# A change to a kernel

A Trainium2 kernel in Tile for eight cores. Each change is traced through the code before it is run; then its result is given, and at the end why.

## The inputs

From the reference program:

~~~python
kernel_name = 'mk_adaln_d1_jaxref_r8_ce9e51'
~~~

The reference program's inputs, by name, type and shape, before any split over the cores:

~~~text
L0_attn_x: bfloat16 [8, 512, 128]
L0_attn_W_in: bfloat16 [256, 128]
L0_attn_W_state: bfloat16 [128, 128]
L0_attn_W_dt: bfloat16 [128, 128]
L0_attn_b_dt: bfloat16 [128]
L0_attn_A_log: bfloat16 [128]
L0_attn_W_C: bfloat16 [128, 128]
L0_attn_D: bfloat16 [128]
L0_attn_W_out: bfloat16 [128, 128]
L0_ffn_Wq: bfloat16 [128, 128]
L0_ffn_bq: bfloat16 [128]
L0_ffn_Wk: bfloat16 [128, 128]
L0_ffn_bk: bfloat16 [128]
L0_ffn_Wv: bfloat16 [128, 128]
L0_ffn_bv: bfloat16 [128]
L0_ffn_Wo: bfloat16 [128, 128]
L0_ffn_bo: bfloat16 [128]
L0_ffn_Wg: bfloat16 [128, 8]
L0_ffn_bg: bfloat16 [8]
L0_ffn_W1: bfloat16 [8, 128, 512]
L0_ffn_b1: bfloat16 [8, 512]
L0_ffn_W2: bfloat16 [8, 512, 128]
L0_ffn_b2: bfloat16 [8, 128]
L0_ffn_g1: bfloat16 [128]
L0_ffn_be1: bfloat16 [128]
L0_ffn_g2: bfloat16 [128]
L0_ffn_be2: bfloat16 [128]
L0_c: bfloat16 [8, 128]
L0_wmod: bfloat16 [128, 768]
~~~

## The kernel

This version passes the check below.

~~~python
import numpy as np
import ml_dtypes
from concourse import mybir
import concourse.bass as bass
BF = mybir.dt.bfloat16
F32 = mybir.dt.float32
I32 = mybir.dt.int32
AX = mybir.AxisListType
ACT = mybir.ActivationFunctionType
ALU = mybir.AluOpType
PE_, ACT_, DVE_ = mybir.EngineType.PE, mybir.EngineType.Activation, mybir.EngineType.DVE
PSUM = bass.MemoryType.PSUM
def input_shard_spec():
    all8 = ("core_a", "core_b", "hbm")
    return {"L0_attn_x": (all8, None, None), "L0_c": (all8, None)}
def _consts():
    ident = np.eye(128, dtype=np.float32)
    hm = (np.arange(128)[:, None] % 32 // 8 == np.arange(4)[None, :]).astype(np.float32)
    sw = np.eye(128, dtype=np.float32)[np.arange(128) ^ 4]
    h16 = (np.arange(128)[:, None] // 8 == np.arange(16)[None, :]).astype(np.float32)
    last = (np.arange(128) == 127).astype(np.float32)[:, None]
    c1 = np.eye(128, dtype=np.float32)
    c1[127, :] = -1.0
    c1[:, 127] = 0.0
    c = np.arange(512)
    tok = (c // 256) * 256 + 2 * (c % 128) + (c % 256) // 128
    i = np.arange(128) % 8
    inv = (1.0 / 10000.0 ** (np.arange(0, 8, 2, dtype=np.float32) / 8)).astype(np.float32)
    ang = tok[None, :].astype(np.float32) * inv[i % 4][:, None]
    cos = np.cos(ang)
    sin = np.sin(ang) * np.where(i < 4, -1.0, 1.0)[:, None]
    guard = np.concatenate([h16 @ h16.T, np.ones((128, 128)), h16], axis=1)
    return (
        guard.astype(ml_dtypes.bfloat16),
        np.concatenate([ident, hm, 1.0 - last, last, c1, sw], axis=1).astype(ml_dtypes.bfloat16),
        np.stack([cos, sin], axis=1).reshape(128, 1024).astype(ml_dtypes.bfloat16),
    )
def kernel(tc, ins, outs):
    nc = tc.nc
    out = outs[0]
    I = ins
    EPS = 1e-5
    SAFE = 75.0
    SPMAX = float(np.log(np.expm1(10.0)))
    c_guard, c_small, c_rope = _consts()
    d_guard = nc.inline_tensor(c_guard, name="cst_guard")
    d_small = nc.inline_tensor(c_small, name="cst_small")
    d_rope = nc.inline_tensor(c_rope, name="cst_rope")
    with (
        tc.sbuf_pool(name="w", bufs=1) as wp,
        tc.sbuf_pool(name="pp", bufs=14) as pp,
        tc.sbuf_pool(name="hp", bufs=3) as hp,
        tc.psum_pool(name="big", bufs=3) as big,
        tc.psum_pool(name="av", bufs=1) as avp,
        tc.psum_pool(name="ms", bufs=1) as ms,
    ):
        def W(shape, dt, name):
            return wp.tile(shape, dt, name=name)
        def chain(shape, dt, name, h):
            return (avp, ms)[h].tile(shape, dt, name=name, tag=("av", "m")[h])
        x_sb = W([128, 2, 2, 128], BF, "x_sb")
        xv = I["L0_attn_x"][0].rearrange("(h p t) d -> p h t d", h=2, p=128)
        cs = W([128, 390], BF, "cs")
        win = W([128, 2, 128], BF, "win")
        wraw = W([128, 3, 128], BF, "wraw")
        wout = W([128, 128], BF, "wout")
        wmod = W([128, 768], BF, "wmod")
        rows = [W([3, 128], BF, "rowsA"), W([4, 128], BF, "rowsB"), W([4, 128], BF, "rowsC")]
        ccol = W([128, 1], BF, "ccol")
        nc.sync.dma_start(x_sb[:, 0], xv[:, 0])
        nc.scalar.dma_start(ccol[:], I["L0_c"][:, :].rearrange("o d -> d o"))
        nc.scalar.dma_start(cs[:], d_small[:, :])
        nc.scalar.preload_act_table_set("natural_log_exp_and_others")
        nc.sync.dma_start(wmod[:], I["L0_wmod"][:, :])
        nc.sync.dma_start(wraw[:, 1], I["L0_attn_W_dt"][:, :])
        nc.sync.dma_start(win[:, 0], I["L0_attn_W_in"][0:128, :])
        nc.sync.dma_start(wraw[:, 0], I["L0_attn_W_state"][:, :])
        nc.sync.dma_start(win[:, 1], I["L0_attn_W_in"][128:256, :])
        nc.sync.dma_start(x_sb[:, 1], xv[:, 1])
        RN = [
            ["L0_attn_b_dt", "L0_attn_A_log", "L0_attn_D"],
            ["L0_ffn_bq", "L0_ffn_bk", "L0_ffn_bv", "L0_ffn_bo"],
            ["L0_ffn_g1", "L0_ffn_be1", "L0_ffn_g2", "L0_ffn_be2"],
        ]
        for k in (0, 2, 1):
            tile_, names = rows[k], RN[k]
            for r, nme in enumerate(names):
                nc.gpsimd.dma_start(tile_[r : r + 1, :], I[nme][:].unsqueeze(0))
        nc.sync.dma_start(wraw[:, 2], I["L0_attn_W_C"][:, :])
        nc.sync.dma_start(wout[:], I["L0_attn_W_out"][:, :])
        wqk = W([128, 2, 128], BF, "wqk")
        nc.sync.dma_start(wqk[:, 1], I["L0_ffn_Wk"][:, :])
        nc.sync.dma_start(wqk[:, 0], I["L0_ffn_Wq"][:, :])
        rope = W([128, 2, 512], BF, "rope")
        nc.sync.dma_start(rope[:], d_rope[:, :].rearrange("p (a b) -> p a b", a=2))
        wv = W([128, 128], BF, "wv")
        nc.sync.dma_start(wv[:], I["L0_ffn_Wv"][:, :])
        wo = W([128, 128], BF, "wo")
        nc.sync.dma_start(wo[:], I["L0_ffn_Wo"][:, :])
        wg = W([128, 8], BF, "wg")
        nc.sync.dma_start(wg[:], I["L0_ffn_Wg"][:, :])
        b2 = W([128, 128], BF, "b2")
        b1p = W([128, 8, 512], BF, "b1p")
        bgp = W([128, 8], BF, "bgp")
        nc.gpsimd.memset(b2[:], 0.0)
        nc.gpsimd.memset(bgp[:], 0.0)
        w1 = W([128, 8, 512], BF, "w1")
        w2 = W([128, 8, 4, 128], BF, "w2")
        for q in range(2):
            nc.sync.dma_start(w1[:, 4 * q : 4 * q + 4], I["L0_ffn_W1"][4 * q : 4 * q + 4].rearrange("e d f -> d e f"))
        for q in range(2):
            nc.sync.dma_start(w2[:, 4 * q : 4 * q + 4], I["L0_ffn_W2"][4 * q : 4 * q + 4].rearrange("e (c p) d -> p e c d", p=128))
        ident = cs[:, 0:128]
        eps_t = W([128, 1], F32, "eps_t")
        nc.vector.memset(eps_t[:], EPS)
        mhalf = W([128, 2], F32, "mhalf")
        nc.vector.memset(mhalf[:], -0.5)
        nc.vector.memset(b1p[:, 0:7], 0.0)
        nc.gpsimd.memset(b1p[:, 7], 0.0)
        def ln_mv(src_aps, nm):
            n = len(src_aps)
            st = W([128, n, 6], F32, nm + "_st")
            mv = W([128, n, 2], F32, nm + "_mv")
            for t, s in enumerate(src_aps):
                nc.vector.bn_stats(st[:, t], s)
            for t in range(n):
                nc.vector.bn_aggr(mv[:, t], st[:, t])
            return mv
        def ln_rstd_act(mv, nm):
            n = mv.shape[1]
            r = W([128, n], F32, nm + "_r")
            lv = W([128, n], F32, nm + "_lv")
            nc.scalar.activation(lv[:], mv[:, :, 1], ACT.Ln, bias=eps_t[:])
            nc.scalar.activation(r[:], lv[:], ACT.Exp, scale=-0.5)
            return r
        def ln_rstd_pool(mv, nm):
            n = mv.shape[1]
            r = W([128, n], F32, nm + "_r")
            lv = W([128, n], F32, nm + "_lv")
            nc.vector.tensor_scalar(lv[:], mv[:, :, 1], EPS, None, ALU.add)
            nc.gpsimd.tensor_tensor(r[:], lv[:], mhalf[:, 0:n], ALU.pow)
            return r
        def ln_stats(src_aps, nm, pool_pow):
            mv = ln_mv(src_aps, nm)
            return mv, (ln_rstd_pool if pool_pow else ln_rstd_act)(mv, nm)
        def clampg(dst, src, n, nm):
            a = W([128, n], F32, nm + "_a")
            nc.vector.scalar_tensor_tensor(a[:], src, -1.0, src, ALU.mult, ALU.max)
            s = W([128, n], F32, nm + "_s")
            nc.vector.tensor_scalar(s[:], src, 0.0, 2.0, ALU.is_ge, ALU.mult)
            nc.vector.tensor_scalar(s[:], s[:], -1.0, None, ALU.add)
            nc.vector.scalar_tensor_tensor(dst, a[:], 0.25, s[:], ALU.max, ALU.mult)
        hT = W([128, 4, 128], BF, "hT")
        h2T = W([128, 4, 128], BF, "h2T")
        qT = W([128, 512], BF, "qT")
        kT = W([128, 512], BF, "kT")
        x2 = W([128, 4, 128], F32, "x2")
        hs = W([128, 512], BF, "hs")
        KM = [W([128, 4, 256], BF, f"KM{h}") for h in range(2)]
        vaug = W([128, 4, 16, 9], BF, "vaug")
        xn = W([128, 4, 128], BF, "xn")
        xn2 = W([128, 4, 128], BF, "xn2")
        sc = W([128, 1], BF, "sc")
        ce = W([128, 2], F32, "ce")
        mod = W([128, 6], F32, "mod")
        ca1 = W([128, 1], F32, "ca1")
        cb1 = W([128, 1], F32, "cb1")
        wT = W([128, 4, 128], BF, "wT")
        A = W([128, 2, 128], BF, "A")
        col = W([128, 11], F32, "col")
        c_bdt, c_alog, c_D, _, _, c_bv, c_bo, c_g1, c_be1, c_g2, c_be2 = [col[:, k : k + 1] for k in range(11)]
        colb = W([128, 3], BF, "colb")
        rt = W([128, 4], F32, "rt")
        nrate = W([128, 1], F32, "nrate")
        hmask = W([128, 6], F32, "hmask")
        woT = W([128, 2, 128], BF, "woT")
        ga = W([128, 1], F32, "ga")
        wos = W([128, 128], BF, "wos")
        wqr = W([128, 2, 128], BF, "wqr")
        MM = W([128, 128], BF, "MM")
        w1p = W([128, 8, 512], BF, "w1p")
        bqr = W([128, 2], F32, "bqr")
        V_ = nc.vector
        S_ = nc.scalar
        T_ = nc.tensor
        def bt(shape, dt, name):
            return big.tile(shape, dt, name=name, tag="b")
        def columns(k):
            n = (3, 4, 4)[k]
            c0 = (0, 3, 7)[k]
            colps = bt([128, n], BF, f"colps{k}")
            T_.transpose(colps[:], rows[k][:], ident[0:n, 0:n])
            V_.tensor_copy(col[:, c0 : c0 + n], colps[:])
            return colps
        def apply_ln(dst, src, mv, r, h):
            for t in range(2):
                V_.tensor_scalar(dst[:, 2 * h + t], src[t], mv[:, t, 0:1], r[:, t : t + 1], ALU.subtract, ALU.mult)
        def transpose2(src, name, h):
            tp = chain([128, 2, 128], BF, f"{name}{h}", h)
            for t in range(2):
                T_.transpose(tp[:, t], src[:, 2 * h + t], ident)
            return tp
        class Half:
            def __init__(self, h):
                self.h = h
                self.sl = slice(256 * h, 256 * h + 256)
            def w(self, nm, dt=F32):
                return W([128, 256], dt, f"{nm}{self.h}")
            def stats1(self):
                self.xs = [x_sb[:, self.h, t] for t in range(2)]
                self.mv = ln_mv(self.xs, f"ln1_{self.h}")
            def rstd1_ln(self):
                self.r = W([128, 2], F32, f"ln1_{self.h}_r")
                self.lv = W([128, 2], F32, f"ln1_{self.h}_lv")
                S_.activation(self.lv[:], self.mv[:, :, 1], ACT.Ln, bias=eps_t[:])
            def rstd1_exp(self):
                S_.activation(self.r[:], self.lv[:], ACT.Exp, scale=-0.5)
            def norm1(self):
                apply_ln(xn, self.xs, self.mv, self.r, self.h)
                self.tp = transpose2(xn, "tp", self.h)
            def modulate1(self):
                dst = hT[:, 2 * self.h : 2 * self.h + 2]
                if self.h == 0:
                    V_.tensor_scalar(dst, self.tp[:], ca1[:], mod[:, 0:1], ALU.mult, ALU.add)
                else:
                    S_.activation(dst, self.tp[:], ACT.Identity, bias=mod[:, 0:1], scale=ca1[:])
                self.pz = bt([128, 4, 256], F32, f"pz{self.h}")
            def mm(self, slot, w_):
                T_.matmul(self.pz[:, slot], lhsT=w_, rhs=hT[:, 2 * self.h : 2 * self.h + 2].rearrange("d t p -> d p t"), start=True, stop=True)
            def xd_(self):
                self.xd = self.w("xd")
                V_.tensor_scalar(self.xd[:], self.pz[:, 0], c_bdt, SPMAX, ALU.add, ALU.min)
            def gs_(self):
                self.gs = self.w("gs", BF)
                V_.tensor_scalar(self.gs[:], self.pz[:, 3], -40.0, None, ALU.max)
            def decay(self, between=None):
                xe = self.w("xe")
                S_.activation(xe[:], self.xd[:], ACT.Exp)
                S_.activation(self.xd[:], xe[:], ACT.Ln, bias=1.0)
                if between:
                    between()
                self.dc = self.w("dc")
                S_.activation(self.dc[:], self.xd[:], ACT.Exp, scale=nrate[:])
            def silu_act(self, k):
                if k == 0:
                    self.sx = [self.w("eg"), self.w("lg"), self.w("sg0", BF)]
                    S_.activation(self.sx[0][:], self.gs[:], ACT.Exp, scale=-1.0)
                elif k == 1:
                    S_.activation(self.sx[1][:], self.sx[0][:], ACT.Ln, bias=1.0)
                else:
                    S_.activation(self.sx[2][:], self.sx[1][:], ACT.Exp, scale=-1.0)
            def silu_mul(self):
                self.sg = self.w("sg", BF)
                V_.tensor_tensor(self.sg[:], self.sx[2][:], self.gs[:], ALU.mult)
            def nb_(self):
                self.nb = self.w("nb")
                V_.scalar_tensor_tensor(self.nb[:], self.dc[:], -1.0, self.pz[:, 2], ALU.add, ALU.mult)
            def scan(self):
                V_.tensor_tensor_scan(hs[:, self.sl], self.dc[:], self.nb[:], 0.0 if self.h == 0 else hs[:, 255:256], ALU.mult, ALU.subtract)
            def py_(self):
                self.py = chain([128, 256], F32, f"py{self.h}", self.h)
                T_.matmul(self.py[:], lhsT=wT[:, 3], rhs=hs[:, self.sl], start=True, stop=True)
            def out_z(self):
                self.z = self.w("z", BF)
                V_.tensor_tensor(self.z[:], self.sg[:], self.py[:], ALU.mult)
            def out_po(self):
                z = self.z
                po = chain([128, 2, 128], F32, f"po{self.h}", self.h)
                zv = z[:].rearrange("d (p t) -> d t p", t=2)
                for t in range(2):
                    T_.matmul(po[:, t], lhsT=hT[:, 2 * self.h + t], rhs=woT[:, 1], start=True, stop=False)
                    T_.matmul(po[:, t], lhsT=zv[:, t], rhs=woT[:, 0], start=False, stop=True)
                self.po = po
            def resid(self):
                h = self.h
                V_.tensor_tensor(x2[:, 2 * h : 2 * h + 2], self.po[:], x_sb[:, h], ALU.add)
                self.x2s = [x2[:, 2 * h + t] for t in range(2)]
                self.mv2 = ln_mv(self.x2s, f"ln2_{h}")
            def rstd2(self):
                self.r2 = (ln_rstd_pool if self.h else ln_rstd_act)(self.mv2, f"ln2_{self.h}")
            def norm2(self):
                h = self.h
                apply_ln(xn2, self.x2s, self.mv2, self.r2, h)
                self.tq = transpose2(xn2, "tq", h)
            def modulate2(self):
                h = self.h
                tq = self.tq
                V_.tensor_scalar(h2T[:, 2 * h : 2 * h + 2], tq[:], cb1[:], mod[:, 3:4], ALU.mult, ALU.add)
            def proj(self, j, pq):
                h2f = h2T[:, 2 * self.h : 2 * self.h + 2].rearrange("p a b -> p (a b)")
                for c, w_ in enumerate((wqk[:, j], wqr[:, j])):
                    T_.matmul(pq[c], lhsT=w_, rhs=h2f, start=True, stop=True)
                setattr(self, f"pq{j}", pq)
                setattr(self, f"e{j}", W([128, 2, 256], BF, f"e{self.h}{j}"))
                setattr(self, f"t{j}", W([128, 2, 256], BF, f"t12{self.h}{j}"))
            def pbias(self, j, c):
                return (col[:, 3 + j : 4 + j], bqr[:, j : j + 1])[c]
            def evac(self, j, c):
                S_.activation(getattr(self, f"e{j}")[:, c], getattr(self, f"pq{j}")[c], ACT.Identity, bias=self.pbias(j, c))
            def turn_sb(self, j, c0, c1):
                V_.tensor_tensor(getattr(self, f"t{j}")[:, c0:c1], getattr(self, f"e{j}")[:, c0:c1], rope[:, c0:c1, self.sl], ALU.mult)
            def turn_ps(self, j, c):
                V_.scalar_tensor_tensor(getattr(self, f"t{j}")[:, c], getattr(self, f"pq{j}")[c], self.pbias(j, c), rope[:, c, self.sl], ALU.add, ALU.mult)
            def turn_sum(self, j):
                t12 = getattr(self, f"t{j}")
                V_.tensor_tensor((qT, kT)[j][:, self.sl], t12[:, 0], t12[:, 1], ALU.add)
            def rotate(self, j):
                for c in range(2):
                    self.turn_ps(j, c)
                self.turn_sum(j)
        H0, H1 = Half(0), Half(1)
        cg = W([128, 272], BF, "cg")
        h16 = W([128, 16], F32, "h16")
        def front():
            H0.stats1()
            S_.activation(ce[:, 0:1], ccol[:], ACT.Exp, scale=-1.0)
            H0.rstd1_ln()
            H0.rstd1_exp()
            V_.tensor_scalar(ce[:, 1:2], ce[:, 0:1], 1.0, None, ALU.add)
            V_.reciprocal(ce[:, 1:2], ce[:, 1:2])
            V_.tensor_tensor(sc[:], ccol[:], ce[:, 1:2], ALU.mult)
            modps = bt([128, 6], F32, "modps")
            for j in range(6):
                T_.matmul(modps[:, j : j + 1], lhsT=wmod[:, 128 * j : 128 * j + 128], rhs=sc[:], start=True, stop=True)
            tps1 = bt([128, 128], BF, "tps1")
            T_.transpose(tps1[:], wraw[:, 1], ident)
            S_.copy(wT[:, 1], tps1[:])
            H0.norm1()
            V_.tensor_copy(mod[:], modps[:])
            V_.tensor_scalar(ca1[:], mod[:, 1:2], 1.0, None, ALU.add)
            H0.modulate1()
            gav = W([128, 2], F32, "gav")
            V_.scalar_tensor_tensor(gav[:, 0:1], mod[:, 2:3], -1.0, mod[:, 2:3], ALU.mult, ALU.max)
            V_.tensor_scalar(gav[:, 1:2], mod[:, 2:3], 0.0, 2.0, ALU.is_ge, ALU.mult)
            aps1 = bt([128, 128], F32, "aps1")
            T_.matmul(aps1[:], lhsT=win[:, 0], rhs=wT[:, 1], start=True, stop=True)
            S_.copy(A[:, 1], aps1[:])
            tps0 = bt([128, 128], BF, "tps0")
            T_.transpose(tps0[:], wraw[:, 0], ident)
            S_.copy(wT[:, 0], tps0[:])
            columns(0)
            V_.tensor_scalar(gav[:, 1:2], gav[:, 1:2], -1.0, None, ALU.add)
            V_.scalar_tensor_tensor(rt[:, 0:1], c_alog, -1.0, c_alog, ALU.mult, ALU.max)
            V_.tensor_scalar(rt[:, 2:3], c_alog, 0.0, 1e-4, ALU.max, ALU.add)
            V_.scalar_tensor_tensor(ga[:], gav[:, 0:1], 0.25, gav[:, 1:2], ALU.max, ALU.mult)
            H0.mm(0, A[:, 1])
            aps0 = bt([128, 128], F32, "aps0")
            T_.matmul(aps0[:], lhsT=win[:, 0], rhs=wT[:, 0], start=True, stop=True)
            S_.activation(rt[:, 1:2], rt[:, 0:1], ACT.Exp, scale=-1.0)
            S_.copy(A[:, 0], aps0[:])
            S_.activation(rt[:, 3:4], rt[:, 1:2], ACT.Ln, bias=1.0)
            tpg = bt([128, 128], BF, "tpg")
            T_.transpose(tpg[:], win[:, 1], ident)
            H0.xd_()
            V_.tensor_copy(wT[:, 2], tpg[:])
            V_.scalar_tensor_tensor(nrate[:], rt[:, 2:3], -1.0, rt[:, 3:4], ALU.mult, ALU.subtract)
            H0.mm(2, A[:, 0])
            H1.stats1()
            H0.decay(H1.rstd1_ln)
            H1.rstd1_exp()
            H0.mm(3, wT[:, 2])
            H0.gs_()
            V_.tensor_copy(hmask[:], cs[:, 128:134])
            tpc = bt([128, 128], BF, "tpc")
            T_.transpose(tpc[:], wraw[:, 2], ident)
            columns(2)
            V_.tensor_scalar(MM[:], cs[:, 134:262], c_g1, None, ALU.mult)
            V_.tensor_copy(wT[:, 3], tpc[:])
            V_.tensor_copy(MM[:, 127:128], c_be1)
            H0.nb_()
            V_.tensor_scalar(wos[:], wout[:], ga[:], None, ALU.mult)
            H0.scan()
            for k in range(3):
                H0.silu_act(k)
            d4 = wqr[:].rearrange("p a (h two f) -> p (a h) two f", two=2, f=4)
            s4 = wqk[:].rearrange("p a (h two f) -> p (a h) two f", two=2, f=4)
            nc.gpsimd.tensor_copy(d4[:, :, 0], s4[:, :, 1])
            nc.gpsimd.tensor_copy(d4[:, :, 1], s4[:, :, 0])
            wops = bt([128, 128], BF, "wops")
            T_.transpose(wops[:], wos[:], ident)
            S_.copy(woT[:, 0], wops[:])
            S_.activation(woT[:, 1], wops[:], ACT.Copy, scale=c_D)
            H0.py_()
            H0.silu_mul()
            H1.norm1()
            H1.modulate1()
            H0.out_z()
            colpsB = columns(1)
            V_.tensor_copy(colb[:], colpsB[:, 0:3])
            H0.out_po()
            V_.tensor_scalar(cb1[:], mod[:, 4:5], 1.0, None, ALU.add)
            H0.resid()
            H1.mm(0, A[:, 1])
            H1.mm(2, A[:, 0])
            H1.mm(3, wT[:, 2])
            bqps = chain([128, 2], F32, "bqps", 1)
            T_.matmul(bqps[:], lhsT=cs[:, 262:390], rhs=colb[:, 0:2], start=True, stop=True)
            wps = [bt([128, 512], F32, "wps"), chain([128, 512], F32, "wps", 1)]
            for e in range(2):
                T_.matmul(wps[e][:], lhsT=MM[:], rhs=w1[:, e], start=True, stop=True)
            H0.rstd2()
            H1.xd_()
            H0.norm2()
            V_.tensor_copy(bqr[:], bqps[:])
            H1.gs_()
            H1.decay()
            H0.modulate2()
            H0.proj(1, [bt([128, 256], F32, f"pk0{c}")[:] for c in range(2)])
            H0.proj(0, [chain([128, 256], F32, f"pq0{c}", c)[:] for c in range(2)])
            H1.nb_()
            V_.tensor_tensor(w1p[:, 0], wps[0][:], b1p[:, 0], ALU.add)
            S_.copy(w1p[:, 1], wps[1][:])
            nc.gpsimd.tensor_tensor(w1p[96:128, 1], w1p[96:128, 1], b1p[96:128, 1], ALU.add)
            H0.evac(1, 0)
            H0.evac(1, 1)
            H0.evac(0, 1)
            H0.turn_ps(0, 0)
            H0.turn_sb(1, 0, 2)
            H0.turn_sb(0, 1, 2)
            H0.turn_sum(1)
            H0.turn_sum(0)
            mask(0, 0)
            for k in range(3):
                H1.silu_act(k)
            H1.scan()
        nc.gpsimd.memset(vaug[:], 1.0)
        nc.sync.dma_start(cg[:], d_guard[:, :])
        nc.sync.dma_start(b2[0:8, :], I["L0_ffn_b2"][:, :])
        nc.sync.dma_start(bgp[127:128, :], I["L0_ffn_bg"][:].unsqueeze(0))
        nc.sync.dma_start(b1p[127:128], I["L0_ffn_b1"][:, :].unsqueeze(0))
        def front_v(h):
            pv = chain([128, 2, 128], F32, f"pv{h}", 0)
            for t in range(2):
                nc.tensor.matmul(pv[:, t], lhsT=h2T[:, 2 * h + t], rhs=wv[:], start=True, stop=True)
            nc.vector.tensor_copy(vaug[:, 2 * h : 2 * h + 2, :, 0:8], pv[:].rearrange("p t (h d) -> p t h d", d=8))
        SCL = float(1.0 / np.sqrt(8.0))
        def mask(kh, hd):
            nc.vector.tensor_scalar(KM[kh][:, hd], kT[:, 256 * kh : 256 * kh + 256], hmask[:, hd : hd + 1], None, ALU.mult)
        def heads(i):
            return [4 * (2 * (i % 2) + a) + i // 2 for a in range(2)]
        def scores(qh, kh, j):
            S = [big.tile([128, 4, 256], F32, name="s", tag="b") for _ in range(2)]
            for k2 in range(2):
                for g in range(4):
                    r = slice(32 * g, 32 * g + 32)
                    nc.tensor.matmul(S[g // 2][:, 2 * (g % 2) + k2], lhsT=KM[kh][r, j, 128 * k2 : 128 * k2 + 128], rhs=qT[r, 256 * qh : 256 * qh + 256], start=True, stop=True)
            for b in range(2):
                P[(qh, kh, 2 * j + b)] = expo(S[b])
        def expo(s):
            p = pp.tile([128, 4, 256], BF, name="p", tag="p")
            nc.scalar.activation(p[:], s[:], ACT.Exp, scale=SCL)
            return p
        P = {}
        av = [avp.tile([128, 2, 16, 9], F32, name=f"av{i}", tag="av") for i in range(2)]
        def avmm(qh, i, P):
            for a in range(2):
                for t in range(2):
                    for kt in range(4):
                        nc.tensor.matmul(
                            av[qh][:, t, heads(i)[a]],
                            lhsT=P[kt // 2][:, 2 * a + kt % 2, 128 * t : 128 * t + 128],
                            rhs=vaug[:, kt, heads(i)[a]],
                            start=(kt == 0),
                            stop=(kt == 3),
                        )
        x1T = W([128, 4, 128], BF, "x1T")
        acc = W([128, 4, 128], F32, "acc")
        comb = W([128, 4, 8], F32, "comb")
        ao = W([128, 4, 128], BF, "ao")
        aoT = W([128, 4, 128], BF, "aoT")
        x1n = W([128, 4, 128], BF, "x1n")
        bo2 = W([128, 1], F32, "bo2")
        h2b = W([128, 4, 128], BF, "h2b")
        MT = W([128, 128], BF, "MT")
        wgp = W([128, 8], BF, "wgp")
        G2 = W([128, 128], F32, "G2")
        B2 = W([128, 128], F32, "B2")
        pps = None
        def prep_post():
            nonlocal pps
            pps = chain([128, 137], F32, "pps", 0)
            nc.tensor.matmul(pps[:, 0:128], lhsT=MM[:], rhs=ident, start=True, stop=True)
            nc.tensor.matmul(pps[:, 128:136], lhsT=MM[:], rhs=wg[:], start=True, stop=True)
            nc.tensor.matmul(pps[:, 136:137], lhsT=wo[:], rhs=colb[:, 2:3], start=True, stop=True)
        def prep_post_evac():
            nc.vector.tensor_copy(MT[:], pps[:, 0:128])
            nc.vector.tensor_tensor(wgp[:], pps[:, 128:136], bgp[:], ALU.add)
            nc.vector.tensor_scalar(bo2[:], pps[:, 136:137], c_bo, None, ALU.add)
        def bias_residual(h):
            for t in (2 * h, 2 * h + 1):
                nc.gpsimd.tensor_scalar(h2b[:, t], h2T[:, t], bo2[:], None, ALU.add)
        def prep_w1(*es):
            wps = [chain([128, 512], F32, "wps", 1 - k) for k in range(len(es))]
            for w_, e in zip(wps, es):
                nc.tensor.matmul(w_[:], lhsT=MM[:], rhs=w1[:, e], start=True, stop=True)
            for w_, e in zip(reversed(wps), reversed(es)):
                nc.vector.tensor_tensor(w1p[:, e], w_[:], b1p[:, e], ALU.add)
        gbr = W([128, 3, 128], F32, "gbr")
        def tail_rows():
            scb = W([128, 128], BF, "scb")
            nc.gpsimd.tensor_copy(scb[:], sc[:].to_broadcast([128, 128]))
            g2b = W([128, 2, 128], BF, "g2b")
            nc.gpsimd.tensor_copy(g2b[:, 0], c_g2.to_broadcast([128, 128]))
            nc.gpsimd.tensor_copy(g2b[:, 1], c_be2.to_broadcast([128, 128]))
            gbp = avp.tile([128, 3, 128], F32, name="gbp", tag="av")
            nc.tensor.matmul(gbp[:, 0], lhsT=scb[:], rhs=wmod[:, 640:768], start=True, stop=True)
            nc.tensor.matmul(gbp[:, 1], lhsT=g2b[:, 0], rhs=ident, start=True, stop=True)
            nc.tensor.matmul(gbp[:, 2], lhsT=g2b[:, 1], rhs=ident, start=True, stop=True)
            return gbp
        def tail_scale():
            gbc = W([128, 128], F32, "gbc")
            clampg(gbc[:], gbr[:, 0], 128, "gb")
            nc.gpsimd.tensor_tensor(G2[:], gbc[:], gbr[:, 1], ALU.mult)
            nc.gpsimd.tensor_tensor(B2[:], gbc[:], gbr[:, 2], ALU.mult)
            for t in range(4):
                nc.gpsimd.tensor_tensor(x2[:, t], x2[:, t], B2[:], ALU.add)
        cbbs = [W([128, 2, 128], BF, f"cbb{i}") for i in range(2)]
        for c_ in cbbs:
            nc.gpsimd.memset(c_[:], 0.0)
        nsafe = W([1, 1], I32, "nsafe")
        use_tm = W([128, 256], mybir.dt.uint16, "use_tm")
        nc.gpsimd.memset(use_tm[:], 0)
        ao_tm = W([128, 4, 128], BF, "ao_tm")
        nc.gpsimd.memset(ao_tm[:], 0.0)
        sq = W([128, 2, 512], BF, "sq")
        def square(j, h):
            src = (kT, qT)[j][:, 256 * h : 256 * h + 256]
            nc.gpsimd.tensor_tensor(sq[:, j, 256 * h : 256 * h + 256], src, src, ALU.mult)
        def guard():
            nc.gpsimd.tensor_copy(h16[:], cg[:, 256:272])
            nmax = W([128, 2], F32, "nmax")
            for j in range(2):
                nps = ms.tile([128, 512], F32, name=f"nps{j}", tag="m")
                nc.tensor.matmul(nps[:], lhsT=cg[:, 0:128], rhs=sq[:, j], start=True, stop=True)
                nc.vector.reduce_max(nmax[:, j : j + 1], nps[:], axis=AX.X)
                yield
            safe = W([128, 1], F32, "safe")
            nc.vector.tensor_tensor(safe[:], nmax[:, 0:1], nmax[:, 1:2], ALU.mult)
            safeb = W([128, 1], BF, "safeb")
            nc.vector.tensor_scalar(safeb[:], safe[:], 8.0 * SAFE * SAFE, None, ALU.is_le)
            yield
            cps = ms.tile([128, 1], F32, name="cps", tag="m")
            nc.tensor.matmul(cps[:], lhsT=cg[:, 128:256], rhs=safeb[:], start=True, stop=True)
            nc.vector.tensor_copy(nsafe[:], cps[0:1, :])
            yield
            yield nc.values_load(nsafe[0:1, 0:1], min_val=0, max_val=128, skip_runtime_bounds_check_because="a count of the 128 partitions")
        def attention_true_max():
            nc.vector.memset(use_tm[:], 1)
            with tc.For_i(0, 16) as hd:
                kh = W([128, 512], BF, "kh")
                nc.vector.tensor_scalar(kh[:], kT[:], h16[:, bass.ds(hd, 1)], None, ALU.mult)
                vh = W([128, 4, 8], BF, "vh")
                nc.vector.tensor_copy(vh[:], vaug[:, :, bass.ds(hd, 1), 0:8].rearrange("p a o d -> p a (o d)"))
                for qt in range(4):
                    sps = ms.tile([128, 512], F32, name=f"sps{qt}", tag="m")
                    nc.tensor.matmul(sps[:], lhsT=qT[:, 128 * qt : 128 * qt + 128], rhs=kh[:], start=True, stop=True)
                    mx = W([128, 3], F32, f"mx{qt}")
                    nc.vector.reduce_max(mx[:, 0:1], sps[:], axis=AX.X)
                    nc.vector.tensor_scalar(mx[:, 1:2], mx[:, 0:1], -SCL, None, ALU.mult)
                    pr = W([128, 4, 128], BF, f"pr{qt}")
                    nc.scalar.activation(pr[:].rearrange("p a b -> p (a b)"), sps[:], ACT.Exp, scale=SCL, bias=mx[:, 1:2], accum_out=mx[:, 2:3])
                    ptp = ms.tile([128, 4, 128], BF, name=f"ptp{qt}", tag="m")
                    for kt in range(4):
                        nc.tensor.transpose(ptp[:, kt], pr[:, kt], ident)
                    prT = W([128, 4, 128], BF, f"prT{qt}")
                    nc.vector.tensor_copy(prT[:], ptp[:])
                    ops = ms.tile([128, 8], F32, name=f"ops{qt}", tag="m")
                    for kt in range(4):
                        nc.tensor.matmul(ops[:], lhsT=prT[:, kt], rhs=vh[:, kt], start=(kt == 0), stop=(kt == 3))
                    nc.vector.reciprocal(mx[:, 0:1], mx[:, 2:3])
                    nc.vector.tensor_scalar(ao_tm[:, qt].rearrange("p (h d) -> p h d", d=8)[:, bass.ds(hd, 1)].rearrange("p o d -> p (o d)"), ops[:], mx[:, 0:1], None, ALU.mult)
        def normalise(i):
            t0 = 2 * i
            rec = W([128, 2, 16], F32, f"rec{i}")
            nc.vector.reciprocal(rec[:], av[i][:, :, :, 8])
            nc.vector.tensor_tensor(
                ao[:, t0 : t0 + 2].rearrange("p t (h d) -> p t h d", d=8),
                av[i][:, :, :, 0:8],
                rec[:].unsqueeze(3).to_broadcast([128, 2, 16, 8]),
                ALU.mult,
            )
            nc.vector.copy_predicated(
                ao[:, t0 : t0 + 2].rearrange("p t d -> p (t d)"),
                use_tm[:],
                ao_tm[:, t0 : t0 + 2].rearrange("p t d -> p (t d)"),
            )
        def post(i):
            t0 = 2 * i
            tpa = ms.tile([128, 2, 128], BF, name=f"tpa{i}", tag="m")
            for t in range(2):
                nc.tensor.transpose(tpa[:, t], ao[:, t0 + t], ident)
            nc.vector.tensor_copy(aoT[:, t0 : t0 + 2], tpa[:])
            yield
            ps = ms.tile([128, 2, 128], F32, name=f"ps{i}", tag="m")
            for t in range(2):
                nc.tensor.matmul(ps[:, t], lhsT=h2b[:, t0 + t], rhs=ident, start=True, stop=False)
                nc.tensor.matmul(ps[:, t], lhsT=aoT[:, t0 + t], rhs=wo[:], start=False, stop=True)
            mv, r = ln_stats([ps[:, t] for t in range(2)], f"ln3_{i}", True)
            for t in range(2):
                nc.vector.tensor_scalar(x1n[:, t0 + t], ps[:, t], mv[:, t, 0:1], r[:, t : t + 1], ALU.subtract, ALU.mult)
            yield
            tpb = ms.tile([128, 2, 128], BF, name=f"tpb{i}", tag="m")
            for t in range(2):
                nc.tensor.transpose(tpb[:, t], x1n[:, t0 + t], ident)
            nc.vector.tensor_scalar(x1T[:, t0 : t0 + 2], tpb[:], hmask[:, 4:5], hmask[:, 5:6], ALU.mult, ALU.add)
            yield
            lg = ms.tile([128, 2, 8], F32, name=f"lg{i}", tag="m")
            for t in range(2):
                nc.tensor.matmul(lg[:, t], lhsT=x1T[:, t0 + t], rhs=wgp[:], start=True, stop=True)
            ls = W([128, 2, 8], F32, f"ls{i}")
            nc.vector.tensor_copy(ls[:], lg[:])
            m8 = W([128, 2, 8], F32, f"m8{i}")
            for t in range(2):
                nc.vector.max(m8[:, t], ls[:, t])
            msum = W([128, 2], F32, f"msum{i}")
            nc.vector.tensor_tensor(msum[:], m8[:, :, 0], m8[:, :, 1], ALU.add)
            mk = W([128, 2, 8], F32, f"mk{i}")
            nc.vector.tensor_tensor(mk[:], ls[:], m8[:, :, 1:2].to_broadcast([128, 2, 8]), ALU.is_ge)
            zz = W([128, 2, 8], F32, f"zz{i}")
            nc.vector.scalar_tensor_tensor(zz[:], ls[:], 2.0, msum[:].unsqueeze(2).to_broadcast([128, 2, 8]), ALU.mult, ALU.subtract)
            yield
            z2 = W([128, 2, 8], F32, f"z2{i}")
            if i == 0:
                nc.scalar.activation(z2[:], zz[:], ACT.Exp, scale=-1.0)
                nc.vector.tensor_scalar(zz[:], z2[:], 1.0, None, ALU.add)
                nc.vector.reciprocal(zz[:], zz[:])
            else:
                nc.scalar.activation(z2[:], zz[:], ACT.Tanh, scale=0.5)
                nc.vector.tensor_scalar(zz[:], z2[:], 0.5, 0.5, ALU.mult, ALU.add)
            nc.vector.tensor_tensor(comb[:, t0 : t0 + 2], mk[:], zz[:], ALU.mult)
            cbb = cbbs[i]
            nc.vector.tensor_copy(cbb[:, :, 0:8], comb[:, t0 : t0 + 2])
            yield
            ctp = ms.tile([128, 2, 128], BF, name=f"ctp{i}", tag="m")
            for t in range(2):
                nc.tensor.transpose(ctp[:, t], cbb[:, t], ident)
            cT = W([128, 2, 128], BF, f"cT{i}")
            nc.vector.tensor_copy(cT[:], ctp[:])
            yield
            pa = ms.tile([128, 2, 128], F32, name=f"pa{i}", tag="m")
            for t in range(2):
                nc.tensor.matmul(pa[:, t], lhsT=x1T[:, t0 + t], rhs=MT[:], start=True, stop=False)
                nc.tensor.matmul(pa[:, t], lhsT=cT[:, t], rhs=b2[:], start=False, stop=True)
            nc.vector.tensor_copy(acc[:, t0 : t0 + 2], pa[:])
        def moe_up(i, e):
            u = big.tile([128, 4, 256], F32, name="u", tag="b")
            xf = x1T[:, 2 * i : 2 * i + 2].rearrange("p a b -> p (a b)")
            for c in range(4):
                nc.tensor.matmul(u[:, c], lhsT=w1p[:, e, 128 * c : 128 * c + 128], rhs=xf, start=True, stop=True)
            hh = hp.tile([128, 4, 256], BF, name="hh", tag="hh")
            nc.scalar.activation(hh[:], u[:], ACT.Gelu)
            return hh
        def moe_down(i, e, hh):
            if e % 2 == 0:
                y = avp.tile([128, 2, 128], F32, name="y", tag="av")
            else:
                y = big.tile([128, 2, 128], F32, name="y", tag="b")
            for t in range(2):
                for c in range(4):
                    nc.tensor.matmul(y[:, t], lhsT=hh[:, c, 128 * t : 128 * t + 128], rhs=w2[:, e, c], start=(c == 0), stop=(c == 3))
            for t in range(2):
                tt = 2 * i + t
                nc.vector.scalar_tensor_tensor(acc[:, tt], y[:, t], comb[:, tt, e : e + 1], acc[:, tt], ALU.mult, ALU.add)
        mine = [W([128, 2, 128], BF, f"mine{i}") for i in range(2)]
        every = [W([128, 8, 256], BF, f"every{i}") for i in range(2)]
        fin = W([128, 4, 128], F32, "fin")
        def final(i):
            t0 = 2 * i
            mv, r = ln_stats([acc[:, t0 + t] for t in range(2)], f"ln4_{i}", True)
            for t in range(2):
                nc.vector.scalar_tensor_tensor(fin[:, t0 + t], acc[:, t0 + t], mv[:, t, 0:1], G2[:], ALU.subtract, ALU.mult)
            for t in range(2):
                nc.vector.scalar_tensor_tensor(mine[i][:, t], fin[:, t0 + t], r[:, t : t + 1], x2[:, t0 + t], ALU.mult, ALU.add)
        U = [(0, 0, j) for j in range(4)] + [(0, 1, j) for j in range(4)] + [(1, kh, j) for j in range(4) for kh in range(2)]
        V = [(i, e) for i in range(2) for e in range(8)]
        HH = {}
        g_post = [post(0), post(1)]
        g_guard = guard()
        def step(g):
            return next(g, None)
        def av_of(p, b):
            qh, kh, j = U[p]
            if kh == 1:
                i = 2 * j + b
                avmm(qh, i, (P[(qh, 0, i)], P[(qh, 1, i)]))
        def slow_path(n_safe):
            with tc.If(n_safe < 128):
                attention_true_max()
        at = {p: [] for p in range(-1, 40)}
        def k1():
            pk = chain([128, 2, 256], F32, "pk1", 1)
            H1.proj(1, [pk[:, c] for c in range(2)])
        def q1():
            pq = chain([128, 2, 256], F32, "pq1", 1)
            H1.proj(0, [pq[:, c] for c in range(2)])
        gbp = []
        at[0] += [
            lambda: mask(0, 1),
            H1.py_,
            lambda: gbp.append(tail_rows()),
            H1.silu_mul,
            H1.out_z,
            lambda: nc.vector.tensor_copy(gbr[:], gbp[0][:]),
            H1.out_po,
            lambda: square(0, 0),
            lambda: square(1, 0),
        ]
        at[1] += [H1.resid, H1.rstd2, lambda: mask(0, 2), lambda: front_v(0), lambda: mask(0, 3)]
        at[2] += [prep_post, H1.norm2, prep_post_evac, H1.modulate2, k1]
        at[3] += [lambda: H1.rotate(1), lambda: mask(1, 0), lambda: front_v(1), lambda: mask(1, 1), q1]
        at[4] += [
            lambda: H1.rotate(0),
            lambda: square(0, 1),
            lambda: square(1, 1),
            lambda: prep_w1(2, 3),
            lambda: mask(1, 2),
            lambda: mask(1, 3),
        ]
        at[6] += [tail_scale, lambda: bias_residual(0), lambda: bias_residual(1)]
        at[9] += [lambda: prep_w1(4, 5)]
        at[15] += [lambda: prep_w1(6)]
        for p in (5, 6, 6, 7):
            at[p].insert(0, lambda: step(g_guard))
        at[8] = [lambda: slow_path(step(g_guard)), lambda: normalise(0)] + at[8]
        for p in (10, 11, 13, 13, 14, 15):
            at[p].append(lambda: step(g_post[0]))
        def attention(lo, hi):
            for p in range(lo, hi):
                qh, kh, j = U[p]
                scores(qh, kh, j)
                if p > 0:
                    av_of(p - 1, 0)
                    av_of(p - 1, 1)
                for fn in at[p]:
                    fn()
        def up(m):
            if m < 16:
                HH[m] = moe_up(*V[m])
        def moe():
            tc.keep_in_program_order(nc.scalar.preload_act_table_set("gelu_and_others"))
            up(0)
            av_of(15, 0)
            up(1)
            av_of(15, 1)
            normalise(1)
            step(g_post[0])
            prep_w1(7)
            up(2)
            for m in range(16):
                moe_down(*V[m], HH.pop(m))
                if m == 7:
                    final(0)
                    exchange(0)
                up(m + 3)
                if m in (0, 1, 3, 4, 5, 6, 7):
                    step(g_post[1])
        with tc.collective(replica_groups=[list(range(8))], shared_outs=[every[0][:], every[1][:]], sems=2) as cc:
            def exchange(i):
                cc.remote_dma_broadcast_einops(every[i][:], mine[i][:].rearrange("p a b -> p (a b)"), remote_sem=cc.sems[i], repeat="R p f -> S p R f")
            def store(i):
                cc.wait_inc(cc.sems[i], 16, acquire=[every[i][:]])
                ov = out[:, 256 * i : 256 * i + 256].rearrange("r (p t) d -> p r (t d)", t=2)
                for q, eng in ((0, nc.sync), (1, nc.scalar)):
                    eng.dma_start(ov[:, 4 * q : 4 * q + 4], every[i][:, 4 * q : 4 * q + 4])
            with tc.manual_schedule(engines={PE_, ACT_, DVE_}):
                front()
                attention(0, 6)
            with tc.manual_schedule(engines={PE_, ACT_}):
                attention(6, 16)
                moe()
            final(1)
            exchange(1)
            store(0)
            store(1)
~~~

## The check

Each version is built for the chip and then run in the instruction-level simulator with its race detector on. The run must end, and the outputs must be finite and agree with the reference within bounds. A version can fail by a data race, a semaphore race, a deadlock, NaN or inf, wrong values, a read of memory that it has not written, or a refusal by the build. The simulator fills memory that was never written with NaN and refuses most reads of bytes that still belong to an earlier tile. Tile gives a tile its slot at its first write; tiles of one tag take their slots in the order in which the code first writes them, while other ready work may be reordered; a deadlock over slots is found when the kernel is built.

## Change 1, to the kernel above

~~~diff
--- before.py
+++ after.py
@@ -108,8 +108,6 @@
         w2 = W([128, 8, 4, 128], BF, "w2")
         for q in range(2):
             nc.sync.dma_start(w1[:, 4 * q : 4 * q + 4], I["L0_ffn_W1"][4 * q : 4 * q + 4].rearrange("e d f -> d e f"))
-        for q in range(2):
-            nc.sync.dma_start(w2[:, 4 * q : 4 * q + 4], I["L0_ffn_W2"][4 * q : 4 * q + 4].rearrange("e (c p) d -> p e c d", p=128))
         ident = cs[:, 0:128]
         eps_t = W([128, 1], F32, "eps_t")
         nc.vector.memset(eps_t[:], EPS)
@@ -311,6 +309,13 @@
         H0, H1 = Half(0), Half(1)
         cg = W([128, 272], BF, "cg")
         h16 = W([128, 16], F32, "h16")
+        nc.gpsimd.memset(vaug[:], 1.0)
+        nc.sync.dma_start(b1p[127:128], I["L0_ffn_b1"][:, :].unsqueeze(0))
+        nc.sync.dma_start(b2[0:8, :], I["L0_ffn_b2"][:, :])
+        nc.sync.dma_start(bgp[127:128, :], I["L0_ffn_bg"][:].unsqueeze(0))
+        nc.sync.dma_start(cg[:], d_guard[:, :])
+        for q in range(2):
+            nc.sync.dma_start(w2[:, 4 * q : 4 * q + 4], I["L0_ffn_W2"][4 * q : 4 * q + 4].rearrange("e (c p) d -> p e c d", p=128))
         def front():
             H0.stats1()
             S_.activation(ce[:, 0:1], ccol[:], ACT.Exp, scale=-1.0)
@@ -399,9 +404,9 @@
             for e in range(2):
                 T_.matmul(wps[e][:], lhsT=MM[:], rhs=w1[:, e], start=True, stop=True)
             H0.rstd2()
+            V_.tensor_copy(bqr[:], bqps[:])
             H1.xd_()
             H0.norm2()
-            V_.tensor_copy(bqr[:], bqps[:])
             H1.gs_()
             H1.decay()
             H0.modulate2()
@@ -423,11 +428,6 @@
             for k in range(3):
                 H1.silu_act(k)
             H1.scan()
-        nc.gpsimd.memset(vaug[:], 1.0)
-        nc.sync.dma_start(cg[:], d_guard[:, :])
-        nc.sync.dma_start(b2[0:8, :], I["L0_ffn_b2"][:, :])
-        nc.sync.dma_start(bgp[127:128, :], I["L0_ffn_bg"][:].unsqueeze(0))
-        nc.sync.dma_start(b1p[127:128], I["L0_ffn_b1"][:, :].unsqueeze(0))
         def front_v(h):
             pv = chain([128, 2, 128], F32, f"pv{h}", 0)
             for t in range(2):
@@ -438,7 +438,7 @@
             nc.vector.tensor_scalar(KM[kh][:, hd], kT[:, 256 * kh : 256 * kh + 256], hmask[:, hd : hd + 1], None, ALU.mult)
         def heads(i):
             return [4 * (2 * (i % 2) + a) + i // 2 for a in range(2)]
-        def scores(qh, kh, j):
+        def scores(qh, kh, j, between=None):
             S = [big.tile([128, 4, 256], F32, name="s", tag="b") for _ in range(2)]
             for k2 in range(2):
                 for g in range(4):
@@ -446,6 +446,8 @@
                     nc.tensor.matmul(S[g // 2][:, 2 * (g % 2) + k2], lhsT=KM[kh][r, j, 128 * k2 : 128 * k2 + 128], rhs=qT[r, 256 * qh : 256 * qh + 256], start=True, stop=True)
             for b in range(2):
                 P[(qh, kh, 2 * j + b)] = expo(S[b])
+                if between and b == 0:
+                    between()
         def expo(s):
             p = pp.tile([128, 4, 256], BF, name="p", tag="p")
             nc.scalar.activation(p[:], s[:], ACT.Exp, scale=SCL)
@@ -586,25 +588,28 @@
             )
         def post(i):
             t0 = 2 * i
-            tpa = ms.tile([128, 2, 128], BF, name=f"tpa{i}", tag="m")
+            def pt(shape, dt, name):
+                return big.tile(shape, dt, name=name, tag="b") if i else ms.tile(shape, dt, name=name, tag="m")
+            tpa = pt([128, 2, 128], BF, name=f"tpa{i}")
             for t in range(2):
                 nc.tensor.transpose(tpa[:, t], ao[:, t0 + t], ident)
             nc.vector.tensor_copy(aoT[:, t0 : t0 + 2], tpa[:])
             yield
-            ps = ms.tile([128, 2, 128], F32, name=f"ps{i}", tag="m")
+            ps = pt([128, 2, 128], F32, name=f"ps{i}")
             for t in range(2):
                 nc.tensor.matmul(ps[:, t], lhsT=h2b[:, t0 + t], rhs=ident, start=True, stop=False)
                 nc.tensor.matmul(ps[:, t], lhsT=aoT[:, t0 + t], rhs=wo[:], start=False, stop=True)
             mv, r = ln_stats([ps[:, t] for t in range(2)], f"ln3_{i}", True)
+            yield
             for t in range(2):
                 nc.vector.tensor_scalar(x1n[:, t0 + t], ps[:, t], mv[:, t, 0:1], r[:, t : t + 1], ALU.subtract, ALU.mult)
             yield
-            tpb = ms.tile([128, 2, 128], BF, name=f"tpb{i}", tag="m")
+            tpb = pt([128, 2, 128], BF, name=f"tpb{i}")
             for t in range(2):
                 nc.tensor.transpose(tpb[:, t], x1n[:, t0 + t], ident)
             nc.vector.tensor_scalar(x1T[:, t0 : t0 + 2], tpb[:], hmask[:, 4:5], hmask[:, 5:6], ALU.mult, ALU.add)
             yield
-            lg = ms.tile([128, 2, 8], F32, name=f"lg{i}", tag="m")
+            lg = pt([128, 2, 8], F32, name=f"lg{i}")
             for t in range(2):
                 nc.tensor.matmul(lg[:, t], lhsT=x1T[:, t0 + t], rhs=wgp[:], start=True, stop=True)
             ls = W([128, 2, 8], F32, f"ls{i}")
@@ -631,13 +636,13 @@
             cbb = cbbs[i]
             nc.vector.tensor_copy(cbb[:, :, 0:8], comb[:, t0 : t0 + 2])
             yield
-            ctp = ms.tile([128, 2, 128], BF, name=f"ctp{i}", tag="m")
+            ctp = pt([128, 2, 128], BF, name=f"ctp{i}")
             for t in range(2):
                 nc.tensor.transpose(ctp[:, t], cbb[:, t], ident)
             cT = W([128, 2, 128], BF, f"cT{i}")
             nc.vector.tensor_copy(cT[:], ctp[:])
             yield
-            pa = ms.tile([128, 2, 128], F32, name=f"pa{i}", tag="m")
+            pa = pt([128, 2, 128], F32, name=f"pa{i}")
             for t in range(2):
                 nc.tensor.matmul(pa[:, t], lhsT=x1T[:, t0 + t], rhs=MT[:], start=True, stop=False)
                 nc.tensor.matmul(pa[:, t], lhsT=cT[:, t], rhs=b2[:], start=False, stop=True)
@@ -647,14 +652,14 @@
             xf = x1T[:, 2 * i : 2 * i + 2].rearrange("p a b -> p (a b)")
             for c in range(4):
                 nc.tensor.matmul(u[:, c], lhsT=w1p[:, e, 128 * c : 128 * c + 128], rhs=xf, start=True, stop=True)
+            if (i, e) == V[-1]:
+                U_last.append(u)
+                return last_expert(15)
             hh = hp.tile([128, 4, 256], BF, name="hh", tag="hh")
             nc.scalar.activation(hh[:], u[:], ACT.Gelu)
             return hh
         def moe_down(i, e, hh):
-            if e % 2 == 0:
-                y = avp.tile([128, 2, 128], F32, name="y", tag="av")
-            else:
-                y = big.tile([128, 2, 128], F32, name="y", tag="b")
+            y = chain([128, 2, 128], F32, "y", e % 2)
             for t in range(2):
                 for c in range(4):
                     nc.tensor.matmul(y[:, t], lhsT=hh[:, c, 128 * t : 128 * t + 128], rhs=w2[:, e, c], start=(c == 0), stop=(c == 3))
@@ -667,13 +672,35 @@
         def final(i):
             t0 = 2 * i
             mv, r = ln_stats([acc[:, t0 + t] for t in range(2)], f"ln4_{i}", True)
+            yield
             for t in range(2):
                 nc.vector.scalar_tensor_tensor(fin[:, t0 + t], acc[:, t0 + t], mv[:, t, 0:1], G2[:], ALU.subtract, ALU.mult)
             for t in range(2):
                 nc.vector.scalar_tensor_tensor(mine[i][:, t], fin[:, t0 + t], r[:, t : t + 1], x2[:, t0 + t], ALU.mult, ALU.add)
+        def last_expert(m):
+            i, e = V[m]
+            u = U_last[0]
+            hh = hp.tile([128, 4, 256], BF, name="hh", tag="hh")
+            for t in range(2):
+                nc.scalar.activation(hh[:, :, 128 * t : 128 * t + 128], u[:, :, 128 * t : 128 * t + 128], ACT.Gelu)
+            S_.preload_act_table_set("natural_log_exp_and_others")
+            return hh
+        def last_down(hh):
+            for t in range(2):
+                tt = 2 + t
+                y = chain([128, 128], F32, f"yl{t}", t)
+                for c in range(4):
+                    nc.tensor.matmul(y[:], lhsT=hh[:, c, 128 * t : 128 * t + 128], rhs=w2[:, 7, c], start=(c == 0), stop=(c == 3))
+                nc.vector.scalar_tensor_tensor(acc[:, tt], y[:], comb[:, tt, 7:8], acc[:, tt], ALU.mult, ALU.add)
+                mv = ln_mv([acc[:, tt]], f"ln4_1{t}")
+                r = (ln_rstd_act if t else ln_rstd_pool)(mv, f"ln4_1{t}")
+                nc.vector.scalar_tensor_tensor(fin[:, tt], acc[:, tt], mv[:, 0, 0:1], G2[:], ALU.subtract, ALU.mult)
+                nc.vector.scalar_tensor_tensor(mine[1][:, t], fin[:, tt], r[:, 0:1], x2[:, tt], ALU.mult, ALU.add)
+                exchange_tile(t)
         U = [(0, 0, j) for j in range(4)] + [(0, 1, j) for j in range(4)] + [(1, kh, j) for j in range(4) for kh in range(2)]
         V = [(i, e) for i in range(2) for e in range(8)]
         HH = {}
+        U_last = []
         g_post = [post(0), post(1)]
         g_guard = guard()
         def step(g):
@@ -718,16 +745,18 @@
         ]
         at[6] += [tail_scale, lambda: bias_residual(0), lambda: bias_residual(1)]
         at[9] += [lambda: prep_w1(4, 5)]
-        at[15] += [lambda: prep_w1(6)]
+        at[10] += [lambda: prep_w1(6)]
         for p in (5, 6, 6, 7):
             at[p].insert(0, lambda: step(g_guard))
         at[8] = [lambda: slow_path(step(g_guard)), lambda: normalise(0)] + at[8]
-        for p in (10, 11, 13, 13, 14, 15):
+        for p in (10, 11, 12, 13, 13, 15):
             at[p].append(lambda: step(g_post[0]))
+        at[12].append(lambda: prep_w1(7))
+        mid = {14: lambda: step(g_post[0])}
         def attention(lo, hi):
             for p in range(lo, hi):
                 qh, kh, j = U[p]
-                scores(qh, kh, j)
+                scores(qh, kh, j, mid.get(p))
                 if p > 0:
                     av_of(p - 1, 0)
                     av_of(p - 1, 1)
@@ -739,36 +768,39 @@
         def moe():
             tc.keep_in_program_order(nc.scalar.preload_act_table_set("gelu_and_others"))
             up(0)
+            up(1)
             av_of(15, 0)
-            up(1)
             av_of(15, 1)
+            step(g_post[0])
             normalise(1)
-            step(g_post[0])
-            prep_w1(7)
             up(2)
-            for m in range(16):
+            step(g_post[1])
+            for m in range(15):
                 moe_down(*V[m], HH.pop(m))
+                if m in (0, 2, 3, 4, 5, 6, 7):
+                    step(g_post[1])
                 if m == 7:
-                    final(0)
+                    step(g_final)
+                if m == 8:
+                    step(g_final)
                     exchange(0)
                 up(m + 3)
-                if m in (0, 1, 3, 4, 5, 6, 7):
-                    step(g_post[1])
-        with tc.collective(replica_groups=[list(range(8))], shared_outs=[every[0][:], every[1][:]], sems=2) as cc:
+            last_down(HH.pop(15))
+        g_final = final(0)
+        with tc.collective(replica_groups=[list(range(8))], shared_outs=[every[0][:], every[1][:]], sems=3) as cc:
             def exchange(i):
                 cc.remote_dma_broadcast_einops(every[i][:], mine[i][:].rearrange("p a b -> p (a b)"), remote_sem=cc.sems[i], repeat="R p f -> S p R f")
+            def exchange_tile(t):
+                cc.remote_dma_broadcast_einops(every[1][:, :, 128 * t : 128 * t + 128], mine[1][:, t], remote_sem=cc.sems[1 + t], repeat="R p f -> S p R f")
             def store(i):
-                cc.wait_inc(cc.sems[i], 16, acquire=[every[i][:]])
+                for q in ((0,), (1, 2))[i]:
+                    cc.wait_inc(cc.sems[q], 16, acquire=[every[i][:]])
                 ov = out[:, 256 * i : 256 * i + 256].rearrange("r (p t) d -> p r (t d)", t=2)
                 for q, eng in ((0, nc.sync), (1, nc.scalar)):
                     eng.dma_start(ov[:, 4 * q : 4 * q + 4], every[i][:, 4 * q : 4 * q + 4])
-            with tc.manual_schedule(engines={PE_, ACT_, DVE_}):
+            with tc.manual_schedule(engines={PE_, ACT_, DVE_, mybir.EngineType.Pool}):
                 front()
-                attention(0, 6)
-            with tc.manual_schedule(engines={PE_, ACT_}):
-                attention(6, 16)
+                attention(0, 16)
                 moe()
-            final(1)
-            exchange(1)
             store(0)
             store(1)
~~~

### Trace

1. The diff, hunk by hunk.
   - The `w2` DMAs move later on the sync queue.
   - The `vaug` memset and the `b1p`, `b2`, `bgp`, `cg` DMAs move up, before `front` is defined.
   - The `bqr` copy moves ahead of `H1.xd_`.
   - `scores` gains a `between` hook.
   - `post` puts its PSUM tiles in `big` tag "b" for i=1 and gains a yield while `ps` is live.
   - `moe_up` diverts expert (1,7) to `last_expert`.
   - `y` uses `chain`, so even e takes "av" and odd e takes "m".
   - `final` becomes a generator. `last_down` and `exchange_tile` are new, and there are three semaphores.
   - `prep_w1(6)` moves to position 10 and `prep_w1(7)` to 12.
   - One manual schedule covers PE, ACT, DVE and Pool.

2. Moved loads. Could a DMA land before the zeroing memset? `nc.vector.memset(b1p[:, 0:7], 0.0)`, `nc.gpsimd.memset(b1p[:, 7], 0.0)` and the `b2` and `bgp` memsets are all still traced earlier, so each DMA has a write-after-write dependency on its memset. `cg` is declared two lines above its use, and `vaug` is declared above as well. `w2` is first read in `moe_down`, long after its new place. No read moves ahead of its writer.

3. The `bqr` copy. `bqps` and then `wps[1]` both take "m", which has one slot. The PE's write to `wps[1]` waits for `V_.tensor_copy(bqr[:], bqps[:])`. Before that copy DVE has only `H0.resid` and earlier work, none of which needs `wps`. `H0.rstd2` runs on ACT and has no DVE instruction. The move shortens the wait. `bqr` is first read in `turn_ps` or `evac`, later.

4. Stage count of `post(0)`. There are now seven yields and eight stages: tpa, ps with statistics, x1n, tpb, lg, gate, ctp, pa.
   - The calls are position 10 (1), 11 (2), 12 (3), 13 (4 and 5), the hook at 14 (6), 15 (7) and the `step(g_post[0])` in `moe` (8).
   - `x1T` is ready at 13 and `up(0)` comes after.
   - `acc` is written by stage 8, before `moe_down(0)`.
   - The gate's Exp at 14 precedes the Gelu table preload.

5. Is `ps0` live across another "m" tile? Stage 2 ends position 11. Position 12 starts with scores (tag "b") and `av_of` (`av[1]`), then stage 3 reads `ps` for the last time. The for loop appends that step before `at[12].append(lambda: prep_w1(7))` runs, so the new `wps` in "m" follows the release. In position 10, `prep_w1(6)` finishes its evacuation before `tpa0`. No cycle forms over the one slot.

6. The "av" tag. `prep_w1(4, 5)` at 9 uses one "av" tile after `normalise(0)` at 8, and `av[1]` is first written at position 10 through `av_of(9, 0)`. `prep_w1(6)` and `prep_w1(7)` each have one element, so `1 - k` is 1 and the tile is in "m". `normalise(1)` precedes `moe_down(0)`, whose `y` is the next "av" tile.

7. `post(1)` in `big`, three slots. The "b" order is u0, u1, u2, tpa1, ps1, u3, u4, u5, then tpb1 at m=3. Stage 2 runs at m=0 and stage 3 at m=2.
   - While ps1 is live, u3 and u4 take the other two slots, which Gelu and the `aoT` copy release.
   - u5 comes from `up(5)` at m=2, after `step(g_post[1])` has read ps1. Even strict rotation closes here.
   - Later tiles (tpb1, lg1, ctp1, pa1) are evacuated inside their own stage.

8. Values of `post(1)`. The stages are 1 before the loop, 2 at m=0, 3 at m=2, 4 at m=3, 5 at m=4, 6 at m=5, 7 at m=6 and 8 at m=7. `up(8)` runs at m=5 and reads `x1T` of half 1, written at m=3. `moe_down(8)` at m=8 reads `comb` from m=5 and adds to `acc` from m=7. All are earlier in program order, so the tracked dependencies run forward.

9. Experts and `hp`. Three `hh` slots are filled by up(0), up(1), up(2), and each `up(m + 3)` follows `moe_down(m)`. At m=12 `up(15)` matches `V[-1]`, appends `u` and returns the `hh` of `last_expert`. `range(15)` stops at 14 and `last_down(HH.pop(15))` takes the rest. The two Gelu calls fill columns 0–127 and 128–255, so every column read was written.
   - Is the table wrong for a later function? The Trainium skill's ScalarE page warns that a function missing from the active set returns garbage without a fault. The new preload of `natural_log_exp_and_others` follows the last Gelu in ACT's manual order, and only Ln and Exp follow. The Tanh of `post(1)` is at m=5, before it.

10. `last_down`. yl0 is in "av" after y of m=14 (e=6), and yl1 is in "m" after y of m=13 (e=5). Both earlier tiles are consumed by their `scalar_tensor_tensor`. `ln_mv` with one source gives [128,1,2], and `mv[:, :, 1]` and `r[:, 0:1]` fit. The names `ln4_10` and `ln4_11` are new and distinct. The Pool `pow` reads only SBUF, so the rule that GpSimd cannot touch PSUM holds. `G2` and the updated `x2` come from position 6.

11. `final(0)`. The first step is at m=7, after `moe_down(7)` completes half 0. The second, at m=8, writes `mine[0]`, and `exchange(0)` follows. `g_final` is bound before `moe()` is called.

12. Pool in program order, and DVE through position 16. Could they close a ring? Walked in program order, every slot is released by instructions preceding the next first write, except `wps` to `pq0[1]` in `front`. There the release is an ACT copy behind `H1.decay`, and that needs only DVE work not reading `pq0`. Pool owns no PSUM slot: its work includes the `d4` copies, the `w1p` add, tail rows, squares, guard copy, tail scale, residual biases, pows and exchanges, each fed from earlier code. No ring is found.

13. The exchange. `mine[1][:, t]` is [128,128] and its destination `every[1][:, :, 128 * t : 128 * t + 128]` is [128,8,128]; the two slices are disjoint and cover 256 columns. `sems[1]` and `sems[2]` each receive one broadcast per core, as `sems[0]` does, so 16 remains the count.
    - Can one tile's increments satisfy the other's wait? No, they are separate semaphores, which is what the Trainium skill's DMA page asks for two transfers in flight.
    - `for q in ((0,), (1, 2))[i]` makes `store(1)` wait on both before the stores. Both waits acquire all of `every[1]`, so the stores are ordered after the second. How the builder treats a repeated acquire is not printed.

14. Weighing. No fault was found. The riskiest new access is the store's read of `every[1]` filled by two broadcasts, closed by the loop of two `wait_inc` calls. The next is `ps1`, live across a yield in "b", closed by stage 3 preceding `up(5)`. The forecast is that the version will pass, with leftover risk in the repeated acquire and the wider manual schedule.

Verdict before the run: it passes the check (chance of passing: 80 in 100).

### Result

The version passed the check.

## Why change 1 passed

A near version deadlocked:

~~~text
concourse.bass_interp.DeadlockException: Deadlock detected!
Tile wps_1075 (needed by I-1076, InstMatmult from kernel.py::497) is waiting for a slot of tag 'm' of pool 'ms' (bufs=1); all of that tag's slots are held by ps0_1014.
If the tiles on a line above must be live at the same time, raise bufs= for their tag or give some of them another tag.
Core 0, ins I-1077, InstTensorTensor from kernel.py::499 deadlocked waiting for instruction I-1076, InstMatmult from kernel.py::497 to complete in instruction I-1077
Core 0, ins I-1078, InstTensorScalarPtr from kernel.py::605 deadlocked waiting for instruction I-1077, InstTensorTensor from kernel.py::499 to start in instruction I-1078
[cut]
~~~

From that version to this one:

~~~diff
--- before.py
+++ after.py
@@ -747,5 +747,4 @@
         at[9] += [lambda: prep_w1(4, 5)]
         at[10] += [lambda: prep_w1(6)]
-        at[12] += [lambda: prep_w1(7)]
         for p in (5, 6, 6, 7):
             at[p].insert(0, lambda: step(g_guard))
@@ -753,4 +752,5 @@
         for p in (10, 11, 12, 13, 13, 15):
             at[p].append(lambda: step(g_post[0]))
+        at[12].append(lambda: prep_w1(7))
         mid = {14: lambda: step(g_post[0])}
         def attention(lo, hi):
~~~

The tightest place is position 12. Stage 2 of `post(0)` ends position 11 with `ps0` still live, because the change put a `yield` between the statistics and the `x1n` normalisation. Pool `ms` has one slot for tag "m", and `prep_w1(7)` also takes its tile there: one argument gives `1 - k` = 1.

The passing version runs `at[12].append(lambda: prep_w1(7))` after the loop that appends `step(g_post[0])`. Stage 3 therefore reads `ps0` for the last time before the `wps` matmul and its evacuation come up.

The near version wrote `at[12] += [lambda: prep_w1(7)]` before that loop, so the order was reversed. The message shows the ring. Tile `wps_1075`, needed by matmul I-1076, waits for the slot held by `ps0_1014`. I-1077, the InstTensorTensor, waits for I-1076. I-1078, the InstTensorScalarPtr, waits for I-1077 to start; its line 605, counted from the hunk header `+588,28`, is the `x1n` normalisation, whose reads would release `ps0`.

DVE is inside `manual_schedule` through `attention(0, 16)`, so the reader could not pass the evacuation. The rule comes from the code and message: in a fixed engine order, the last reader of a `bufs=1` tile must not stand behind an instruction that needs the tag's next tile.

On a chip. No chip run of this version is shown, and a pass in the simulator leaves that open.

The trace in hindsight. The forecast was right, and step 5 decided it: `ps0`'s last read precedes the new `wps`, exactly the order the near version breaks.

Step 12 is false: "every slot is released by instructions preceding the next first write, except `wps` to `pq0[1]`". Two more exceptions exist. `bqps` to `wps[1]` is released by the later `bqr` copy, as step 3 itself says. `pz1`, `wps[0]` and `pk00` fill the three "b" slots, so `pk01` waits for the later `H1.nb_` or the `w1p[:, 0]` add. Neither release needs the blocked matmul. Its opening words "DVE through position 16" are also wrong: the positions end at 15, and the one schedule holds DVE through `moe()` too.

Step 2's "two lines above its use" is false: the `cg` DMA is six lines below its declaration.

Step 13's open doubt closes: `wait_inc` only declares a count, and later reads of `every[1]` wait for both.

To carry over. When a change adds a yield while a tile of a one-slot tag is live and places the reading engine under a manual schedule, check that the tile's last reader comes before the next tile of that tag, in the real order in which callbacks are appended.
